# A change to a kernel

A Trainium2 kernel in raw Bass. Each change is traced through the code before it is run; then its result is given, and at the end why.

## The inputs

From the reference program:

~~~python
kernel_name = 'mk_xattn_seq_d2_seqx_r8_6b010e'
~~~

The reference program's inputs, by name, type and shape:

~~~text
x: float32 [64, 128, 160]
ctx_768: float32 [64, 77, 96]
L0_xattn_n1_g: float32 [160]
L0_xattn_n1_b: float32 [160]
L0_xattn_q1: float32 [160, 160]
L0_xattn_k1: float32 [160, 160]
L0_xattn_v1: float32 [160, 160]
L0_xattn_o1_w: float32 [160, 160]
L0_xattn_o1_b: float32 [160]
L0_xattn_n2_g: float32 [160]
L0_xattn_n2_b: float32 [160]
L0_xattn_q2: float32 [160, 160]
L0_xattn_k2: float32 [96, 160]
L0_xattn_v2: float32 [96, 160]
L0_xattn_o2_w: float32 [160, 160]
L0_xattn_o2_b: float32 [160]
L0_xattn_n3_g: float32 [160]
L0_xattn_n3_b: float32 [160]
L0_xattn_ff_w1: float32 [160, 1280]
L0_xattn_ff_b1: float32 [1280]
L0_xattn_ff_w2: float32 [640, 160]
L0_xattn_ff_b2: float32 [160]
L1_xattn_g1: float32 [160]
L1_xattn_be1: float32 [160]
L1_xattn_wq1: float32 [160, 1280]
L1_xattn_wk1: float32 [160, 1280]
L1_xattn_wv1: float32 [160, 1280]
L1_xattn_wo1: float32 [1280, 160]
L1_xattn_bo1: float32 [160]
L1_xattn_g2: float32 [160]
L1_xattn_be2: float32 [160]
L1_xattn_wq2: float32 [160, 1280]
L1_xattn_wk2: float32 [96, 1280]
L1_xattn_wv2: float32 [96, 1280]
L1_xattn_wo2: float32 [1280, 160]
L1_xattn_bo2: float32 [160]
L1_xattn_g3: float32 [160]
L1_xattn_be3: float32 [160]
L1_xattn_w_ff1: float32 [160, 1280]
L1_xattn_b_ff1: float32 [1280]
L1_xattn_w_ff2: float32 [640, 160]
L1_xattn_b_ff2: float32 [160]
~~~

## The kernel

This version passes the check below. Parts that the changes do not touch are left out, as marked.

~~~python
import numpy as np
import concourse.bass as bass
from concourse import mybir
from contextlib import ExitStack
F32 = mybir.dt.float32
F32R = mybir.dt.float32r
ALU = mybir.AluOpType
ACT = mybir.ActivationFunctionType
AX = mybir.AxisListType
P = 128
SEQS, TOK, D = 64, 128, 160
CTX_TOK, CTX_D = 77, 96
# ... lines 13 to 18 left out
GROUPS = HEADS // GROUP
PAIR = 2
# ... lines 21 to 25 left out
QUAD = 4
# ... lines 27 to 35 left out
class Machine:
# ... lines 37 to 39 left out
    def semaphore(self, name):
# ... lines 41 to 44 left out
class NormState:
    def __init__(self, m, tag, make, small):
# ... lines 47 to 68 left out
        self.s_high = sem("high_ready")
        self.s_split = sem("split_ready")
class Norm:
# ... lines 72 to 92 left out
    def gpsimd_centre(self, e, n, seq):
        nc, m, t = self.m.nc, self.m, self.t
        nc.gpsimd.tensor_tensor(t.centred[:], m.xpair(seq), t.moments[:, :, 0:1].broadcast_to([P, PAIR, D]),
                                ALU.subtract).then_inc(t.s_centred, 1)
# ... lines 97 to 124 left out
    def scalar_affine(self, e, n, par, bank, parts_used):
# ... lines 126 to 141 left out
        nc.scalar.copy(t.high[par][:], t.y[:, 0, :]).then_inc(t.s_high, 1)
        nc.scalar.copy(t.yhigh[:], t.y[:, 1, :]).then_inc(t.s_high, 1)
    def vector_split(self, e, n, par):
        nc, m, t, n = self.m.nc, self.m, self.t, n + self.offset
        e.wait_ge(t.s_high, n * 2 + 2)
        nc.vector.tensor_tensor(t.low[par][:], t.y[:, 0, :], t.high[par][:].bitcast(F32), ALU.subtract)
# ... lines 148 to 150 left out
class Weights:
# ... lines 152 to 164 left out
    def begin(self, tag, spare, parts):
# ... lines 166 to 170 left out
        self.s_high = m.semaphore(f"{tag}_high")
# ... lines 172 to 195 left out
    def scalar_high(self, act, u):
# ... lines 197 to 206 left out
        self.m.nc.scalar.copy(self.like(out, compact), self.ordered(self.plain[u][0:rows, 0:cols], compact)).then_inc(self.s_high, 1)
# ... lines 208 to 214 left out
    def gpsimd_low(self, pool, u):
# ... lines 216 to 218 left out
        pool.wait_ge(self.s_high, u + 1)
        self.m.nc.gpsimd.tensor_tensor(low[0:rows, 0:cols], self.plain[u][0:rows, 0:cols], high[0:rows, 0:cols].bitcast(F32),
                                       ALU.subtract).then_inc(self.s_rest, 1)
    def vector_rest(self, dve, u):
# ... lines 223 to 228 left out
        dve.wait_ge(self.s_high, u + 1)
# ... lines 230 to 234 left out
        else:
            nc.vector.tensor_tensor(self.like(low[0:rows, 0:cols], compact), w, self.like(high[0:rows, 0:cols].bitcast(F32), compact),
                                    ALU.subtract).then_inc(self.s_rest, 1)
# ... lines 238 to 241 left out
class Params:
# ... lines 243 to 246 left out
    def loads(self, g, b, out_bias, b1=None):
# ... lines 248 to 253 left out
        if b1 is not None:
            loads.append((self.bias1[:], b1.rearrange("(t p) -> p t", p=P)))
        return loads
class QuadNorm:
# ... lines 258 to 283 left out
    def gpsimd_centre(self, e, n, seq):
# ... lines 285 to 287 left out
        nc.gpsimd.tensor_tensor(t.centred[:], m.xquad(seq), t.moments[:, :, 0:1].broadcast_to([P, QUAD, D]),
                                ALU.subtract).then_inc(t.s_centred, 1)
# ... lines 290 to 326 left out
    def scalar_high(self, e, n, par, part, parts_used=None):
# ... lines 328 to 333 left out
        nc.scalar.copy((t.yhigh if part else t.high[par])[:], t.y[:, part, :]).then_inc(t.s_high, 1)
    def vector_low(self, e, n, par):
        t = self.t
        e.wait_ge(t.s_high, 2 * (n + self.offset) + 1)
        self.m.nc.vector.tensor_tensor(t.low[par][:], t.y[:, 0, :], t.high[par][:].bitcast(F32), ALU.subtract)
    def vector_stack(self, e, n, par):
        t = self.t
        e.wait_ge(t.s_high, 2 * (n + self.offset) + 2)
# ... lines 342 to 344 left out
class CrossContext:
    def __init__(self, m, sb):
        self.ctx_in = [sb(f"ctx_in{i}", [P, PAIR, CTX_D]) for i in range(2)]
        self.high = [sb(f"ctx_high{i}", [P, PAIR * CTX_TOK], F32R) for i in range(2)]
        self.low = [sb(f"ctx_low{i}", [P, PAIR * CTX_TOK], F32R) for i in range(2)]
        self.s_in = [m.semaphore(f"ctx_in{i}") for i in range(2)]
        self.s_T = m.semaphore("ctxT")
        self.s_high = m.semaphore("ctx_high")
        self.s_split = m.semaphore("ctx_split")
def attention_small_weights(m, number, params, g, b, wq, wk, wv, bo):
    return Weights(m, number, [(wq, D, 8.0 ** -0.5, True), (wk, D, 1.0, True), (wv, D, 1.0, False)], params.loads(g, b, bo))
def attention_small(m, tag, wo, context, params, weights, state, front, following, following_params, first_gelu):
# ... lines 357 to 369 left out
    with ExitStack() as ctx:
        sb = lambda name, shape, dt=F32: ctx.enter_context(nc.sbuf_tensor(f"{tag}_{name}", shape, dt))
        sem = lambda name: m.semaphore(f"{tag}_{name}")
        bank = lambda name: ctx.enter_context(nc.psum_tensor(f"{tag}_{name}_bank", [P, 512], F32))
        banks2 = lambda name: ctx.enter_context(nc.psum_tensor(f"{tag}_{name}_banks", [P, 2, 512], F32))
        scores, scoresT, heads_bank = banks2("scores"), banks2("scoresT"), bank("heads")
        even_bank, odd_bank, max_bank = bank("even"), bank("odd"), bank("max")
# ... lines 377 to 392 left out
        ctx_in = sb("ctx_in", [P, QUAD, CTX_D])
        ctx_high = sb("ctx_high", [P, QUAD * CTX_TOK], F32R)
        ctx_low = sb("ctx_low", [P, QUAD * CTX_TOK], F32R)
        s_ctx_in = sem("ctx_in")
        s_ctxT = sem("ctxT")
        s_ctx_high = sem("ctx_high")
        s_ctx_split = sem("ctx_split")
# ... lines 400 to 544 left out
        def _(act):
            def step(k):
                s, local, ahead = k % QUNITS, k // QUNITS, quad_of(k) + 2
                tile = projection_at(k - 1)
                if tile:
# ... lines 550 to 555 left out
                    nc.scalar.copy(compact[:, half, 0, 0:width], (even_bank, odd_bank)[half][0:HALF, 0:width]).then_inc(s_proj_high, 1)
                if s == 0 and crossed(ahead - 1) and live(ahead - 1, TOTAL):
                    act.wait_ge(s_ctxT, ahead - QUADS)
                    act.wait_ge(s_vproj, 2 * (ahead - 1))
                    nc.scalar.copy(ctx_high[0:CTX_D, :], even_bank[0:CTX_D, 0:QUAD * CTX_TOK]).then_inc(s_ctx_high, 1)
# ... lines 561 to 568 left out
                if values:
# ... lines 570 to 576 left out
                    nc.scalar.copy(v[par][0:NK, 2 * c:2 * c + 2, :, 0:32:SPREAD],
                                   (even_bank, odd_bank)[c][0:NK, 0:2 * D].rearrange("p (a h d) -> p a h d", a=2, h=HEADS)).then_inc(s_v, 1)
                if s in (5, 7) and live(ahead, NORMS):
                    norm.scalar_affine(act, ahead, (s - 5) // 2, odd_bank if ahead == 0 and s == 7 else even_bank)
# ... lines 581 to 618 left out
        def _(dve):
            def step(k):
# ... lines 621 to 623 left out
                if result:
# ... lines 625 to 628 left out
                    nc.vector.tensor_tensor(x2, odd_bank[:, 0:2 * D].rearrange("p (a d) -> p a d", a=2), x2,
# ... lines 630 to 637 left out
                if s == 0 and crossed(ahead - 1) and live(ahead - 1, TOTAL):
                    dve.wait_ge(s_ctx_high, ahead - QUADS)
                    nc.vector.tensor_tensor(ctx_low[0:CTX_D, :], even_bank[0:CTX_D, 0:QUAD * CTX_TOK], ctx_high[0:CTX_D, :].bitcast(F32),
                                            ALU.subtract).then_inc(s_ctx_split, 1)
# ... lines 642 to 660 left out
                if tile:
# ... lines 662 to 666 left out
                    nc.vector.tensor_tensor(compact[:, half, 1, 0:width], (even_bank, odd_bank)[half][0:HALF, 0:width],
                                            compact[:, half, 0, 0:width].bitcast(F32), ALU.subtract).then_inc(s_proj_split, 1)
# ... lines 669 to 697 left out
        def _(pe):
# ... lines 699 to 757 left out
            def project(k):
                tile = projection_at(k)
                if not tile:
                    return
                t, n, par = tile
                half = t % 2
                cols = slice(half * HALF, (half + 1) * HALF)
                if t == 0:
                    pe.wait_ge(state.s_split, n + 1)
                if t < 2 and due(n):
                    pe.wait_ge(s_v, 2 * n - 1 + t)
                cross, NK = crossed(n), keys_of(n)
                if cross and t == 0:
                    pe.wait_ge(s_ctx_split, n - QUADS + 1)
                if n == QUADS and t == 0:
                    weights[1].wait_split(pe)
                if t >= 2:
                    pe.wait_ge(s_proj_split, 4 * n + t - 1)
                hh, hl, hs = norm.high[par][:], norm.low[par][:], norm.stack[par][0:STACK, :]
                out_bank = (even_bank, odd_bank)[half]
                wh, wl, ws = wparts[layer_of(n)][t // 2]
                keep_busy(k)(out_bank)
                if t >= 2 and cross:
                    ch, cl = ctx_high[0:CTX_D, :], ctx_low[0:CTX_D, :]
                    last = products(nc, out_bank[0:HALF, 0:QUAD * NK],
                                    [(wh[0:CTX_D, cols], ch), (wh[0:CTX_D, cols], cl), (wl[0:CTX_D, cols], ch)])
                else:
                    last = products(nc, out_bank[0:HALF, :],
                                    [(wh[:, cols], hh), (wh[:, cols], hl), (wl[:, cols], hh), (ws[0:STACK, cols], hs)])
                last.then_inc(s_proj, 1)
# ... lines 788 to 801 left out
            def step(k):
# ... lines 803 to 818 left out
                project(k)
# ... lines 820 to 834 left out
                if s == 4 and live(ahead, NORMS):
# ... lines 836 to 844 left out
                    if ahead == 0:
                        norm.tensor_transpose(pe, ahead, 1, bank=odd_bank)
# ... lines 847 to 850 left out
                if values:
# ... lines 852 to 862 left out
                    keep_busy(k)((even_bank, odd_bank)[c])
                    for i in range(2):
                        tok = slice((2 * c + i) * NK, (2 * c + i + 1) * NK)
                        place = (even_bank, odd_bank)[c][0:NK, i * D:(i + 1) * D]
                        if cross:
                            ch, cl = ctx_high[0:CTX_D, tok], ctx_low[0:CTX_D, tok]
                            last = products(nc, place, [(ch, vh[0:CTX_D, :]), (ch, vl[0:CTX_D, :]), (cl, vh[0:CTX_D, :])])
# ... lines 870 to 874 left out
                if result:
# ... lines 876 to 885 left out
                    keep_busy(k)(odd_bank)
                    for i in range(2):
                        tok = slice((2 * i + c) * P, (2 * i + c + 1) * P)
                        for half in range(2):
                            last = nc.tensor.matmul(odd_bank[:, i * D:(i + 1) * D], out[:, half, tok], w_out[layer_of(n)][:, half, :],
                                                    start=(half == 0), stop=(half == 1))
                    last.then_inc(s_y, 1)
                if s == 9 and crossed(ahead) and live(ahead, TOTAL):
# ... lines 894 to 896 left out
                    for a in range(QUAD):
                        last = nc.tensor.transpose(even_bank[0:CTX_D, a * NK:(a + 1) * NK], ctx_in[0:NK, a, :], m.ident[0:NK, 0:NK])
# ... lines 899 to 906 left out
def attention_wide(m, tag, cross, wo, context, weights, norm, following, next_norm, crossing, used=()):
    nc = m.nc
    dh = 64
    NKC = CTX_TOK
# ... lines 911 to 919 left out
    with ExitStack() as ctx:
        sb = lambda name, shape, dt=F32: ctx.enter_context(nc.sbuf_tensor(f"{tag}_{name}", shape, dt))
        sem = lambda name: m.stage_semaphore(f"{tag}_{name}")
        bank = lambda name: ctx.enter_context(nc.psum_tensor(f"{tag}_{name}_bank", [P, 512], F32))
        banks2 = lambda name: ctx.enter_context(nc.psum_tensor(f"{tag}_{name}_banks", [P, 2, 512], F32))
        scores, pt = banks2("scores"), banks2("pt")
        out_bank, y_bank, even_bank, odd_bank = bank("out"), bank("y"), bank("even"), bank("odd")
# ... lines 927 to 939 left out
        ctx_high, ctx_low, s_ctx_split = crossing.high, crossing.low, crossing.s_split
# ... lines 941 to 975 left out
        def context_at(q, k):
            n = pair_of(q, k) + 2
            if cross:
                return n if not isinstance(n, int) or 2 <= n < PAIRS else None
            return n - PAIRS if isinstance(n, int) and PAIRS <= n < PAIRS + 2 else None
# ... lines 981 to 990 left out
        def _(sp):
            def step(q, k):
                n = context_at(q, k)
                if k % GROUPS == 0 and n is not None:
                    par = (k // GROUPS) % 2
                    source = context(address(sp, seq_ahead(q, k) if cross else n * PAIR))
                    if due(n - 1):
                        sp.wait_ge(crossing.s_T, n - 1)
                    sp.dma_start(crossing.ctx_in[par][0:NKC, :, :], source).then_inc(crossing.s_in[par], 16)
            sp.dma_start(m.wo[:, 0:TILES, :], wo.rearrange("(t p) n -> p t n", p=P)).then_inc(s_wo_in, 16)
            for semaphore in used:
                sp.sem_clear(semaphore)
            following.sync_loads(sp, 0, following.early)
            following.sync_params(sp)
            run(sp, step)
        @block.gpsimd
        def _(pool):
            def step(q, k):
                n, s = unit_of(q, k), k % GROUPS
                which, ahead, seq = norm_at(q, k)
                if s == 2 and which:
                    which.gpsimd_h(pool, ahead)
                if s == 3 and which:
                    which.gpsimd_bias(pool, ahead, seq)
                if live(n - 1, WUNITS):
                    i = (k - 1) % 5
                    pool.wait_ge(s_rsums, n)
                    nc.gpsimd.tensor_tensor(probs[i][:], probs[i][:], rsums[(k - 1) % 2][:].unsqueeze(2).broadcast_to([P, UNIT, NK]),
                                            ALU.mult).then_inc(s_probs, 1)
                if s == 1 and which:
                    which.gpsimd_rstd(pool, ahead)
                    which.gpsimd_centre(pool, ahead, seq)
            def hand_over(k):
                if cross:
                    if k == 1:
                        next_norm.gpsimd_centre(pool, 0, 0)
                    if k == 2:
                        next_norm.gpsimd_h(pool, 0)
                    if k == 4:
                        next_norm.gpsimd_bias(pool, 0, 0)
                    if k == 6:
                        next_norm.gpsimd_centre(pool, 1, QUAD)
                    if k == 8:
                        next_norm.gpsimd_h(pool, 1)
                    if k == 9:
                        next_norm.gpsimd_bias(pool, 1, QUAD)
                u = k - SPLIT_AT
                if 0 <= u < len(following.units) and not following.units[u][1]:
                    following.gpsimd_low(pool, u)
            run(pool, step, hand_over)
        @block.scalar
        def _(act):
            def exponentials(q, k, first, last):
                n, i = unit_of(q, k), k % 5
                if not live(n, WUNITS):
                    return
                for h in range(first, last):
                    if h % GROUP == 0:
                        act.wait_ge(s_negmax, 2 * n + 1 + h // GROUP)
                        if h == 0 and due(n - 4):
                            act.wait_ge(s_pt, n - 4)
                    done = nc.scalar.activation(probs[i][:, h, :], scores[:, h // GROUP, h % GROUP * NK:(h % GROUP + 1) * NK], ACT.Exp,
                                                bias=negmax[k % 2][:, h:h + 1], scale=1.0)
                if last == UNIT:
                    done.then_inc(s_exp, 1)
            def tile_out(q, k, which):
                tile = projection_at(q, k)
                if tile:
                    g, n, par, r = tile
                    act.wait_ge(s_qkproj, 2 * r + which + 1)
                    nc.scalar.copy(qk[:, 2 * g + which, :], (even_bank, odd_bank)[which][:, 0:KCOL + PAIR * NK]).then_inc(s_qk, 1)
            def values_out(q, k):
                tile = projection_at(q, k)
                if tile:
                    g, n, par, r = tile
                    act.wait_ge(s_vproj, r + 1)
                    if due((n - 2) * GROUPS + min(GROUPS, 2 * g + 2)):
                        act.wait_ge(s_out, (n - 2) * GROUPS + min(GROUPS, 2 * g + 2))
                    for a, col, width, at in value_pieces(g):
                        done = nc.scalar.copy(v[2 * par + a][0:NK, col // dh:(col + width) // dh, :],
                                              even_bank[0:NK, at:at + width].rearrange("p (h d) -> p h d", d=dh))
                    done.then_inc(s_v, 1)
            def step(q, k):
                s = k % GROUPS
                par = (k // GROUPS) % 2
                which, ahead, seq = norm_at(q, k)
                if s == 3 and which:
                    which.scalar_affine(act, ahead, par, odd_bank, (s_vproj, (pair_of(q, k) + 1) * GROUPS))
                n = context_at(q, k)
                if s == 4 and n is not None:
                    act.wait_ge(crossing.s_T, n + 1)
# ... lines 1082 to 1090 stand in the diff
                u = k - SPLIT_AT
                if 0 <= u < len(following.units):
                    act.wait_ge(s_vproj, WUNITS)
                    if following.units[u][1]:
                        act.wait_ge(s_out, WUNITS - GROUPS)
                    following.scalar_high(act, u)
                if cross and k in (6, 7):
                    next_norm.scalar_affine(act, 0, k - 6, odd_bank)
                    next_norm.scalar_high(act, 0, 0, k - 6)
            run(act, step, hand_over)
        @block.vector
        def _(dve):
            def step(q, k):
                n, s = unit_of(q, k), k % GROUPS
                which, ahead, seq = norm_at(q, k)
                if s == 1 and which:
                    which.wait_stats(dve, ahead)
                if live(n - Y_LAG, WUNITS):
                    dve.wait_ge(s_out, n - Y_LAG + 1)
                    if due(n - Y_LAG):
                        dve.wait_ge(s_y, n - Y_LAG)
                    nc.vector.tensor_copy(outT[:], out_bank[:]).then_inc(s_outT, 1)
                if live(n, WUNITS):
                    for j in range(2):
                        if j == 0:
                            dve.wait_ge(s_scores, n + 1)
                            if due(n - 1):
                                dve.wait_ge(s_exp, n - 1)
                        nc.vector.tensor_reduce(out=negmax[k % 2][:, j * GROUP:(j + 1) * GROUP],
                                                in_=scores[:, j, 0:GROUP * NK].rearrange("p (h k) -> p h k", h=GROUP), axis=AX.X,
                                                op=ALU.max, negate=True).then_inc(s_negmax, 1)
                if s == 1 and which:
                    which.vector_moments(dve, ahead)
                if live(n - 1, WUNITS):
                    i = (k - 1) % 2
                    dve.wait_ge(s_exp, n)
                    if due(n - 2):
                        dve.wait_ge(s_probs, n - 2)
                    nc.vector.tensor_reduce(out=sums[i][:], in_=probs[(k - 1) % 5][:], axis=AX.X, op=ALU.add).then_inc(s_sums, 1)
                    dve.wait_ge(s_sums, n)
                    nc.vector.reciprocal(rsums[i][:], sums[i][:]).then_inc(s_rsums, 1)
                if live(n - T_LAG, WUNITS):
                    dve.wait_ge(s_pt, n - T_LAG + 1)
                    if due(n - T_LAG):
                        dve.wait_ge(s_out, n - T_LAG)
                    nc.vector.tensor_copy(probsT[0:NK, :, :].rearrange("p (j h) k -> p j (h k)", j=2), pt[0:NK, :, :]).then_inc(s_probsT, 1)
                if live(n - Y_LAG, WUNITS) and (k - Y_LAG) % GROUPS == GROUPS - 1:
                    pair = pair_of(q, k - Y_LAG)
                    dve.wait_ge(s_y, n - Y_LAG + 1)
                    dve.wait_ge(done.s_biased, BASE + pair + 1)
                    x2 = m.xpair(q * 4 + 2 * ((k - Y_LAG) // GROUPS))
                    nc.vector.tensor_tensor(x2, y_bank[:, 0:PAIR * D].rearrange("p (a d) -> p a d", a=PAIR), x2, ALU.add).then_inc(s_resid, 1)
                if s == 0 and which:
                    if which is next_norm:
                        dve.wait_ge(s_resid, ahead + 1)
                    which.vector_stats(dve, ahead, seq)
                context_n = context_at(q, k)
                if s == 4 and context_n is not None:
                    par = (k // GROUPS) % 2
                    dve.wait_ge(crossing.s_high, context_n + 1)
                    nc.vector.tensor_tensor(ctx_low[par][0:CTX_D, :], odd_bank[0:CTX_D, 0:PAIR * NKC],
                                            ctx_high[par][0:CTX_D, :].bitcast(F32), ALU.subtract).then_inc(s_ctx_split, 1)
                if s == 4 and which:
                    which.vector_split(dve, ahead, (k // GROUPS) % 2)
            def hand_over(k):
                if k in (0, 1):
                    following.vector_scale(dve, k)
                if cross:
                    if k in (0, 5):
                        dve.wait_ge(s_resid, 2 * (k // 5) + 2)
                        next_norm.vector_stats(dve, k // 5, QUAD * (k // 5))
                    if k in (1, 6):
                        next_norm.wait_stats(dve, k // 5)
                        next_norm.vector_moments(dve, k // 5)
                    if k == 8:
                        next_norm.vector_low(dve, 0, 0)
                    if k == 9:
                        next_norm.vector_stack(dve, 0, 0)
                u = k - SPLIT_AT
                if 0 <= u < len(following.units) and following.units[u][1]:
                    following.vector_rest(dve, u)
            run(dve, step, hand_over)
        @block.tensor
        def _(pe):
            def scores_step(q, k):
                n, g = unit_of(q, k), k % GROUPS
                if not live(n, WUNITS):
                    return
                if due(n):
                    pe.wait_ge(s_exp, n)
                pe.wait_ge(s_qk, 2 * n + 2)
                for c in range(2):
                    for a in range(PAIR):
                        for j in range(2):
                            rows, t, col = slice(dh * j, dh * j + dh), 2 * g + c, (2 * c + a) * NK
                            last = nc.tensor.matmul(scores[:, j, col:col + NK], qk[rows, t, a * P:(a + 1) * P],
                                                    qk[rows, t, KCOL + a * NK:KCOL + (a + 1) * NK], start=True, stop=True)
                last.then_inc(s_scores, 1)
            def transpose_step(q, k):
                n = unit_of(q, k)
                if not live(n, WUNITS):
                    return
                pe.wait_ge(s_probs, n + 1)
                if due(n):
                    pe.wait_ge(s_probsT, n)
                for h in range(UNIT):
                    last = nc.tensor.transpose(pt[0:NK, h // GROUP, h % GROUP * P:(h % GROUP + 1) * P], probs[k % 5][:, h, :], m.ident[:])
                last.then_inc(s_pt, 1)
            def output_step(q, k):
                n, g = unit_of(q, k), k % GROUPS
                if not live(n, WUNITS):
                    return
                pe.wait_ge(s_outT, n + 1)
                if isinstance(n, int) and n == 0:
                    pe.wait_ge(s_wo_in, 16)
                if g == 0 and due(pair_of(q, k)):
                    pe.wait_ge(s_resid, pair_of(q, k))
                for c in range(2):
                    for a in range(PAIR):
                        last = nc.tensor.matmul(y_bank[:, a * D:(a + 1) * D], outT[:, (2 * c + a) * P:(2 * c + a + 1) * P],
                                                m.wo[:, 2 * g + c, :], start=(g == 0 and c == 0 and a == 0),
                                                stop=(g == GROUPS - 1 and c == 1 and a == PAIR - 1))
                last.then_inc(s_y, 1)
            def project(q, k, which):
                tile = projection_at(q, k)
                if not tile:
                    return
                g, n, par, r = tile
                if which == 0:
                    if g == 0:
                        pe.wait_ge(done.s_split, BASE + n + 1)
                        if cross:
                            pe.wait_ge(s_ctx_split, n + 1)
                    if due(r):
                        pe.wait_ge(s_v, r)
                elif g == 3:
                    pe.wait_ge(done.s_y, 2 * (BASE + capped(n + 2, PAIRS if cross else PAIRS + 2)))
                elif cross and g == 4:
                    pe.wait_ge(s_ctx_split, capped(n + 2, PAIRS))
                elif g == 4 and isinstance(n, int) and n == PAIRS - 1:
                    pe.wait_ge(s_ctx_split, 1)
                elif due(2 * r):
                    pe.wait_ge(s_qk, 2 * r)
                t, place = 2 * g + which, (even_bank, odd_bank)[which]
                cols = slice(t * P, (t + 1) * P)
                (qh, ql, qs), (kh, kl, ks) = m.wparts[0], m.wparts[1]
                hh, hl, hs = norm.high[par][:], norm.low[par][:], norm.stack[par][0:STACK, :]
                products(nc, place[:, 0:KCOL], [(qh[:, cols], hh), (qh[:, cols], hl), (ql[:, cols], hh), (qs[0:STACK, cols], hs)])
                keys = place[:, KCOL:KCOL + PAIR * NK]
                if cross:
                    ch, cl = ctx_high[par][0:CTX_D, :], ctx_low[par][0:CTX_D, :]
                    last = products(nc, keys, [(kh[0:CTX_D, cols], ch), (kh[0:CTX_D, cols], cl), (kl[0:CTX_D, cols], ch)])
                else:
                    last = products(nc, keys, [(kh[:, cols], hh), (kh[:, cols], hl), (kl[:, cols], hh), (ks[0:STACK, cols], hs)])
                last.then_inc(s_qkproj, 1)
            def project_values(q, k):
                tile = projection_at(q, k)
                if not tile:
                    return
                g, n, par, r = tile
                pe.wait_ge(s_qk, 2 * r + 1)
                vh, vl, vs = m.wparts[2]
                for a, col, width, at in value_pieces(g):
                    cols, place = slice(col, col + width), even_bank[0:NK, at:at + width]
                    if cross:
                        tok = slice(a * NK, (a + 1) * NK)
                        ch, cl = ctx_high[par][0:CTX_D, tok], ctx_low[par][0:CTX_D, tok]
                        last = products(nc, place, [(ch, vh[0:CTX_D, cols]), (ch, vl[0:CTX_D, cols]), (cl, vh[0:CTX_D, cols])])
                    else:
                        tok = slice(a * P, (a + 1) * P)
                        hh, hl, hs = norm.high[par][:, tok], norm.low[par][:, tok], norm.stack[par][0:STACK, tok]
                        last = products(nc, place, [(hh, vh[:, cols]), (hh, vl[:, cols]), (hl, vh[:, cols]), (hs, vs[0:STACK, cols])])
                last.then_inc(s_vproj, 1)
            def values_step(q, k):
                n, g, par = unit_of(q, k), k % GROUPS, (k // GROUPS) % 2
                if not live(n, WUNITS):
                    return
                pe.wait_ge(s_probsT, n + 1)
                if due(n):
                    pe.wait_ge(s_outT, n)
                if g == 0:
                    pe.wait_ge(s_v, (pair_of(q, k) + 1) * GROUPS)
                for c in range(2):
                    for a in range(PAIR):
                        for j in range(2):
                            i = 2 * c + a
                            last = nc.tensor.matmul(out_bank[dh * j:dh * j + dh, i * P:(i + 1) * P],
                                                    v[2 * par + a][0:NK, 4 * g + 2 * c + j, :], probsT[0:NK, j * GROUP + i, :],
                                                    start=True, stop=True)
                last.then_inc(s_out, 1)
            def step(q, k):
                s, nxt = k % GROUPS, pair_of(q, k) + 1
                scores_step(q, k)
                which, ahead, seq = norm_at(q, k)
                if s == 3 and which:
                    pe.wait_ge(s_qk, capped(2 * GROUPS * nxt + 6, 2 * WUNITS))
                    which.tensor_transpose(pe, ahead, odd_bank)
                n = context_at(q, k)
                if s == 4 and n is not None:
                    cpar = (k // GROUPS) % 2
                    pe.wait_ge(s_qk, capped(2 * GROUPS * nxt + 8, 2 * WUNITS))
                    pe.wait_ge(done.s_y, 2 * (which.offset + ahead) + 2)
                    if cross:
                        pe.wait_ge(crossing.s_in[cpar], (q + (k // GROUPS + 2 - cpar) // 2 + 1) * 16)
                    else:
                        pe.wait_ge(crossing.s_in[cpar], 16)
                    for a in range(PAIR):
# ... lines 1298 to 1307 stand in the diff
                if cross and k in (6, 7):
                    if k == 6:
                        pe.wait_ge(s_qk, 2 * WUNITS)
                    else:
                        pe.wait_ge(next_norm.t.s_y, 1)
                    next_norm.tensor_transpose(pe, 0, k - 6, bank=odd_bank)
            run(pe, step, hand_over)
def feed_forward_weights(m, number, params, g, b, w1, b1, b2):
    return Weights(m, number, [(w1, 2 * FF, 1.0, False)], params.loads(g, b, b2, b1))
def feed_forward(m, tag, gelu, w2, params, norm, w1_parts, split_ready, following=None, next_norm=None, out=None):
    nc, bias1 = m.nc, params.bias1
    TILES = FF // P
    with ExitStack() as ctx:
        sb = lambda name, shape, dt=F32: ctx.enter_context(nc.sbuf_tensor(f"{tag}_{name}", shape, dt))
        sem = lambda name: m.semaphore(f"{tag}_{name}")
        bank = lambda name: ctx.enter_context(nc.psum_tensor(f"{tag}_{name}_bank", [P, 512], F32))
        value_bank, gate_bank = [bank(f"value{i}") for i in range(2)], [bank(f"gate{i}") for i in range(2)]
        y_bank = [bank(f"y{i}") for i in range(2)]
        h_bank = bank("h")
        norm.bank, done, BASE = h_bank, norm.t, norm.offset
        w_out = sb("w_out", [P, TILES, D])
        gate = [sb(f"gate{i}", [P, QUAD * P]) for i in range(2)]
        hidden = [sb(f"hidden{i}", [P, QUAD * P]) for i in range(2)]
        s_up = sem("up")
        s_gate = sem("gate_ready")
        s_hidden = sem("hidden_ready")
        s_down = sem("down")
        s_resid = sem("resid")
        s_store = sem("store")
        s_w2_in = sem("w2_in")
        if following:
            following.begin(f"{tag}_next", [sb(f"spare{i}", [P, STAGE_WIDE])[:] for i in range(3)], m.wparts)
        block = ctx.enter_context(nc.Block())
        BODY = 2 * TILES
        TOTAL = QUADS * TILES
        number = lambda q, k: q * BODY + k
        quad_of = lambda q, k: q * 2 + k // TILES
        seq_of = lambda q, k: q * 8 + 4 * (k // TILES)
        def run(engine, step, hand_over=lambda k: None):
            for k in range(BODY):
                step(0, k)
            with engine.Fori(1, QUADS // 2 - 1) as q:
                for k in range(BODY):
                    step(q, k)
            for k in range(BODY + 2):
                step(QUADS // 2 - 1, k)
                if following:
                    hand_over(k)
        def split_at(q, k):
            n = quad_of(q, k) + 1
            return n if not isinstance(n, int) or split_ready <= n < QUADS else None
        @block.sync
        def _(sp):
            sp.dma_start(w_out[:], w2.rearrange("(t p) n -> p t n", p=P)).then_inc(s_w2_in, 16)
            if following:
                following.sync_loads(sp, 0, len(following.units))
                following.sync_params(sp)
            if out is None:
                return
            def step(q, k):
                n = number(q, k)
                if (k - 1) % TILES == TILES - 1 and live(n - 1, TOTAL):
                    seq = address(sp, seq_of(q, k - 1))
                    sp.wait_ge(s_resid, quad_of(q, k - 1) + 1)
                    sp.dma_start(out[bass.ds(seq, QUAD), :, :].rearrange("s p d -> p s d"), m.xquad(seq)).then_inc(s_store, 16)
            run(sp, step)
            sp.wait_ge(s_store, 16 * QUADS)
        @block.gpsimd
        def _(pool):
            def step(q, k):
                s, ahead = k % TILES, quad_of(q, k) + 2
                if live(ahead, QUADS):
                    if s == 1:
                        norm.gpsimd_centre(pool, ahead, seq_of(q, k) + 8)
                    if s == 2:
                        norm.gpsimd_h(pool, ahead)
                    if s == 4:
                        norm.gpsimd_bias(pool, ahead, seq_of(q, k) + 8)
            def hand_over(k):
                if k in (1, 4):
# ... lines 1388 to 1395 left out
        def _(act):
            def step(q, k):
# ... lines 1398 to 1404 left out
                if s in (0, 1) and ahead is not None:
# ... lines 1406 to 1414 left out
        def _(dve):
            def step(q, k):
# ... lines 1417 to 1427 left out
                if (k - 1) % TILES == TILES - 1 and live(n - 1, TOTAL):
                    dve.wait_ge(s_down, n)
                    dve.wait_ge(done.s_biased, BASE + quad_of(q, k - 1) + 1)
                    for b in range(2):
                        x2 = m.xpair(seq_of(q, k - 1) + 2 * b)
                        last = nc.vector.tensor_tensor(x2, y_bank[b][:, 0:2 * D].rearrange("p (a d) -> p a d", a=2), x2, ALU.add)
# ... lines 1434 to 1436 left out
                if split_at(q, k) is not None and s == 2:
                    norm.vector_low(dve, ahead - 1, (k // TILES + 1) % 2)
                if split_at(q, k) is not None and s == 3:
# ... lines 1440 to 1454 left out
        def _(pe):
            def step(q, k):
# ... lines 1457 to 1481 left out
                if s in (0, 1) and ahead is not None:
# ... lines 1483 to 1490 left out
def build(nc, A, out):
    m = Machine(nc)
    with ExitStack() as ctx:
        m.ctx = ctx
        sb = lambda name, shape, dt=F32: ctx.enter_context(nc.sbuf_tensor(name, shape, dt))
# ... lines 1496 to 1566 left out
        crossing = CrossContext(m, sb)
# ... lines 1568 to 1577 left out
        attention_wide(m, "a1", False, L1("wo1"), context, weights[3], self_norm, weights[4], cross_norm, crossing)
        a1_stage, a1_semaphores = m.stage, m.stage_semaphores
        m.stage, m.stage_semaphores = ctx.enter_context(ExitStack()), []
        attention_wide(m, "c1", True, L1("wo2"), context, weights[4], cross_norm, weights[5], last_norm, crossing, a1_semaphores)
# ... lines 1582 to 1596 left out
~~~

## The check

Each version is built for the chip and then run in the instruction-level simulator with its race detector on. The run must end, and the outputs must be finite and agree with the reference within bounds. A version can fail by a data race, a semaphore race, a deadlock, NaN or inf, wrong values, a read of memory that it has not written, or a refusal by the build. The simulator fills memory that was never written with NaN and refuses most reads of bytes that still belong to an earlier tile.

## Change 1, to the kernel above

~~~diff
--- before.py
+++ after.py
@@ -1082,9 +1082,9 @@
                     if cross and due((n - 1) * GROUPS):
                         act.wait_ge(s_vproj, (n - 1) * GROUPS)
                     nc.scalar.copy(ctx_high[par][0:CTX_D, :], odd_bank[0:CTX_D, 0:PAIR * NKC]).then_inc(crossing.s_high, 1)
-                exponentials(q, k, 0, 6)
+                exponentials(q, k, 0, 4)
                 tile_out(q, k, 0)
-                exponentials(q, k, 6, 8)
+                exponentials(q, k, 4, 8)
                 tile_out(q, k, 1)
                 values_out(q, k)
             def hand_over(k):
@@ -1298,10 +1298,10 @@
                         last = nc.tensor.transpose(odd_bank[0:CTX_D, a * NKC:(a + 1) * NKC], crossing.ctx_in[cpar][0:NKC, a, :],
                                                    m.ident[0:NKC, 0:NKC])
                     last.then_inc(crossing.s_T, 1)
+                project(q, k, 0)
+                project(q, k, 1)
                 transpose_step(q, k - T_LAG)
                 output_step(q, k - Y_LAG)
-                project(q, k, 0)
-                project(q, k, 1)
                 project_values(q, k)
                 values_step(q, k - T_LAG)
             def hand_over(k):
~~~

### Trace

1. The diff by hunk.
 - Scalar queue, `step`: the split of `exponentials` moves from 0–6 and 6–8 to 0–4 and 4–8. It touches `probs[i]`, `scores`, `negmax`, `s_negmax`, `s_pt`, `s_exp`, and the place of `tile_out(q, k, 0)`, which reads `even_bank`.
 - Tensor queue, `step`: `project(q, k, 0)` and `project(q, k, 1)` move ahead of `transpose_step` and `output_step`. It touches `even_bank`, `odd_bank`, `pt`, `y_bank`, and the waits on `s_split`, `s_v`, `s_y`, `s_ctx_split`, `s_qk`, `s_probs`, `s_probsT`, `s_outT`.

2. Scalar hunk. Could a head lose its `s_negmax` wait? The wait stands at `h % GROUP == 0` and asks `2 * n + 1 + h // GROUP`. DVE makes two reductions per unit over `GROUP` heads each, and UNIT 8 with two halves gives GROUP 4. So h=0 waits for 2n+1 and h=4 for 2n+2, as before. `s_exp` is still incremented only when `last == UNIT`, on h=7. The `s_pt` wait stays at h=0. Nothing is lost.

3. Which tile does `project` handle at step k? At s==4 PE waits `s_qk` for `2 * GROUPS * nxt + 8` with `nxt` the next pair, so four tiles of pair `nxt` are already copied out. The tile at s==4 is therefore g=4 of pair n = pair+1. The projection runs one pair ahead; `projection_at` itself is left out.

4. Do the ordinary waits of the moved calls hold? `project(…, 0)` asks `s_v >= r` and `project(…, 1)` asks `s_qk >= 2 * r`; both come from the scalar queue's step k-1. There `exponentials` needs `s_pt` for the unit five before its own, so with a five-slot `probs` and a transpose lag below five that transpose lies in an earlier PE step. `s_negmax` of step k-1 comes from DVE step k-1, which uses PE step k-1 or earlier. These close.

5. g==3: `project(…, 1)` waits `done.s_y`, apparently raised through `scalar_affine`, whose body is left out. That call stands at the head of the scalar step, and PE issues the norm transpose before `project`. Its extra `s_vproj` threshold, `(pair + 1) * GROUPS`, was reached at the end of the previous pair. No cycle shows in the printed lines.

6. g==4: `project(…, 1)` waits `s_ctx_split`. Who raises it, and after what? For `cross`, the target is `capped(n + 2, PAIRS)`, which is pair+3; context index pair+2 gives exactly that count. Without `cross` it is `pe.wait_ge(s_ctx_split, 1)` at n == PAIRS-1, that is pair PAIRS-2, where `context_at` gives `n - PAIRS` = 0. So both targets need the split that DVE makes in the very same step k.

7. DVE order in step k: outT copy, negmax, sums, then `dve.wait_ge(s_pt, n - T_LAG + 1)` before the `probsT` copy, and only later `if s == 4 and context_n is not None` with the increment of `s_ctx_split`. The `s_pt` value needed belongs to unit k - T_LAG. PE raises it in `transpose_step(q, k - T_LAG)` of step k, now issued after `project(q, k, 1)`.

8. Concrete trip in a1, with GROUPS 5 and PAIRS 32 (64 sequences in pairs): pair 30, s=4, unit 154. PE stands at `s_ctx_split >= 1`, value 0. DVE stands at `s_pt >= 154 - T_LAG + 1`, while PE has raised only 154 - T_LAG. Can DVE pass that wait by other means? Only `transpose_step` increments `s_pt`, once per unit. The Trainium skill says each engine has its own instruction stream and engines meet only through semaphores; on the DVE queue the later split cannot overtake the blocked copy. The cycle is closed.

9. Before the change `transpose_step` came first, so DVE could copy `probsT` and reach the split. Could the scalar queue break it? It makes `s_high`, which the split needs but which does not raise `s_pt`. The same cycle would recur in c1 at each s==4 with a context, and a `y_bank` residual wait lies in the same stretch of DVE code.

10. Weighing: the scalar hunk is harmless. The PE reorder makes PE wait for a DVE instruction that sits behind a wait on PE's own later transpose. It does not depend on timing, and a1 meets it before any output is stored. The forecast is a hang.

Verdict before the run: it deadlocks (chance of passing: 3 in 100).

### Result

The version deadlocked.

~~~text
DeadlockException: Deadlock detected!
simulate(): machine quiescent with 28 timeline(s) still parked — deadlock:
  core 0 I-20548: parked on SemWait { wait: SyncWait { sync_type: semaphore, id: 220, ant_name: Some("a1_rsums_ready"), wait_mode: sem_ge_imm, wait_value: Some(155), wait_reg: None }, receive_overhead_ns: 35 }
  core 0 I-21308: parked on SemWait { wait: SyncWait { sync_type: semaphore, id: 212, ant_name: Some("a1_qkproj"), wait_mode: sem_ge_imm, wait_value: Some(320), wait_reg: None }, receive_overhead_ns: 8 }
  core 0 I-21893: parked on SemWait { wait: SyncWait { sync_type: semaphore, id: 222, ant_name: Some("a1_pt"), wait_mode: sem_ge_imm, wait_value: Some(153), wait_reg: None }, receive_overhead_ns: 11 }
  core 0 I-23720: parked on SemWait { wait: SyncWait { sync_type: semaphore, id: 200, ant_name: Some("ctx_split"), wait_mode: sem_ge_imm, wait_value: Some(1), wait_reg: None }, receive_overhead_ns: 29 }
[cut]
~~~

## Trying a fix

Steps 6 to 8 found this: PE (`I-23720`) waits for `ctx_split` 1 while DVE (`I-21893`) waits for `a1_pt` 153, which makes T_LAG 2 at unit 154. `a1_rsums_ready` 155 and `a1_qkproj` 320 wait behind them. `transpose_step` must precede `project(q, k, 1)`.

~~~diff
--- before.py
+++ after.py
@@ -1300,6 +1300,6 @@
                     last.then_inc(crossing.s_T, 1)
                 project(q, k, 0)
+                transpose_step(q, k - T_LAG)
                 project(q, k, 1)
-                transpose_step(q, k - T_LAG)
                 output_step(q, k - Y_LAG)
                 project_values(q, k)
~~~

PE raises `s_pt` to 153 before it asks for `s_ctx_split`, so DVE copies `probsT` and makes the split; c1 runs the same code. `output_step` stays last of the four calls: the lags put the residual wait on `s_y` likely at s=2, where `project(q, k, 1)` needs only the scalar queue's previous step. `project(q, k, 0)` likewise needs earlier work. The risk left is a dependency in left-out norm bodies. Chance of passing: 90 in 100.

The patched version passed the check.

The run confirms that the order `project(q, k, 0)`, `transpose_step`, `project(q, k, 1)` ends the deadlock; the patched version was not run on a chip. "`transpose_step` must precede `project(q, k, 1)`" is too strong: moving DVE's context subtract ahead of its `s_pt` wait is another place to mend. The reason given for leaving `output_step` last rests on `Y_LAG`, whose line is left out; the pass shows only that this order does not block, not at which s the residual wait falls. The patch cures the fault but gives up the second projection's lead over the transposes, at every step, although the second projection awaits the split only at g = 4. The scalar hunk was not tested alone, but the patched version keeps it and passed.

## Why change 1 failed

The deciding rule comes from the code: an in-order queue may not wait for an increment that stands, on another queue, behind a wait on its own later work. Before the change PE issued the transposes ahead of both projections, so DVE's `s_pt` wait could pass. The Trainium skill's page on debugging hangs lists unsatisfiable semaphore waits as a cause of kernel hangs, so a chip would hang too (not run).

The trace in hindsight. The forecast of a hang was right. Steps 6 to 8 hold and decided it. Recounted: 64/2 = 32 pairs, pair 30 at s = 4 is unit 30·5 + 4 = 154, and the tile projected there is r = 31·5 + 4 = 159.

The trace had to leave T_LAG symbolic; the value 2 settles step 4's premise of a lag below five. Step 3 inferred the unseen `projection_at` from the `s_qk` threshold, and r = 159 agrees with 320 = 2·159 + 2. Step 5 guessed that `done.s_y` is raised in `scalar_affine`, most of whose body is left out.

Step 9's recurrence in c1 was not reached in the failing version. The patched version changes the PE order in the `step` that both stages share, which removes it there as well.

To carry over. When a block holding a semaphore wait is moved earlier on one queue, find the instruction that raises the semaphore on the other queue and list every wait in front of it. If one of those needs, directly or through a further queue, work that the move has put behind the block, the queues form a cycle.
